# A change to a kernel

A Trainium2 kernel in raw Bass. Each change is traced through the code before it is run; then its result is given, and at the end why.

## The inputs

The reference program's inputs, by name, type and shape:

~~~text
x: float32 [6250, 256]
src: int32 [100000]
dst: int32 [100000]
edge_attr_256: float32 [100000, 256]
edge_attr_64: float32 [100000, 64]
edge_weight: float32 [100000]
L0_gnn_W: float32 [256, 256]
L0_gnn_att_src: float32 [4, 64]
L0_gnn_att_dst: float32 [4, 64]
L0_gnn_bias: float32 [256]
L0_gnn_prelu_a: float32 [1]
L1_gnn_W1: float32 [256, 256]
L1_gnn_b1: float32 [256]
L1_gnn_W2: float32 [256, 256]
L1_gnn_b2: float32 [256]
L1_gnn_gamma: float32 [256]
L1_gnn_beta: float32 [256]
L2_gnn_W: float32 [256, 256]
L2_gnn_b: float32 [256]
L3_gnn_Wq: float32 [256, 256]
L3_gnn_bq: float32 [256]
L3_gnn_Wk: float32 [256, 256]
L3_gnn_bk: float32 [256]
L3_gnn_Wv: float32 [256, 256]
L3_gnn_bv: float32 [256]
L3_gnn_We: float32 [64, 32]
L3_gnn_be: float32 [32]
L3_gnn_Wo: float32 [256, 256]
L3_gnn_bo: float32 [256]
L3_gnn_ln1_g: float32 [256]
L3_gnn_ln1_b: float32 [256]
L3_gnn_ln2_g: float32 [256]
L3_gnn_ln2_b: float32 [256]
L3_gnn_W1: float32 [256, 1024]
L3_gnn_b1: float32 [1024]
L3_gnn_W2: float32 [1024, 256]
L3_gnn_b2: float32 [256]
L3_gnn_alpha: float32 [1]
L3_gnn_beta: float32 [1]
~~~

## The kernel

This version passes the check below. Parts that the changes do not touch are left out, as marked.

~~~python
import numpy as np
from contextlib import ExitStack, contextmanager
import concourse.bass as bass
from concourse import mybir
F32 = mybir.dt.float32
I32 = mybir.dt.int32
BF16 = mybir.dt.bfloat16
ALU = mybir.AluOpType
ACT = mybir.ActivationFunctionType
AX = mybir.AxisListType
P = 128
N = 6250
E = 100000
D = 256
NODE_TILES = -(-N // P)
# ... lines 16 to 18 left out
SPARE_ROW = NODE_TILES * P
GROUP = 4
RING = 4
STEPS = -(-(EDGE_TILES + NODE_TILES - 1) // (GROUP * RING)) * GROUP * RING
PASSES = STEPS // (GROUP * RING)
SEL_TILES = 7
IDX_ROWS = SEL_TILES * P
EA_TILES = STEPS - (NODE_TILES - 1)
# ... lines 27 to 36 left out
    def sem(name):
        held.append(nc.alloc_semaphore(name=name))
        return held[-1]
# ... lines 40 to 43 left out
class Chain:
    def __init__(self, eng, sem, base=0):
        self.eng, self.sem, self.base, self.n = eng, sem, base, 0
    def tick(self, ins):
        ins.then_inc(self.sem, 1)
        self.n += 1
        return ins
    def wait(self):
        self.eng.wait_ge(self.sem, self.base + self.n)
    def then(self, ins):
        self.tick(ins)
        self.wait()
def long_loop(eng, start, end):
    return eng.bass.Fori(start, end, engines=bass.OrderedEngineSet([eng.engine]), hint_back_edge=True)
# ... lines 58 to 66 left out
def wait_if_any(eng, sem, count):
    if not isinstance(count, int) or count > 0:
        eng.wait_ge(sem, count)
def one_ahead(eng, nc, table, top, ahead, now, depth=1):
    def one_pass(it, last):
        steps = None
        if table is not None:
            steps = load_indices(nc, eng, table, it * (RING * GROUP), RING * GROUP, top)
        for q in range(RING):
# ... lines 76 to 79 left out
            now(it, q, steps)
# ... lines 81 to 86 left out
def load_indices(nc, eng, row, at, count, top):
    _, values = nc.values_load_multi_w_load_instructions(
        row[0:1, bass.ds(at, count)], engines=[eng.engine], min_val=0, max_val=top,
        skip_runtime_bounds_check_because="step tables are built in range by prepare()")
# ... lines 91 to 93 left out
def allocate(nc, ctx):
    k = Shared()
    def sb(name, shape, dt=F32):
        return ctx.enter_context(nc.sbuf_tensor(name, shape, dt))
    def dram(name, shape, dt=F32):
        return nc.dram_tensor(name, shape, dt, kind="Internal").ap()
    k.lane = sb("lane", [P, 1])
    k.iota = sb("iota", [P, P])
    k.ident = sb("ident", [P, P])
    k.src_idx = sb("src_idx", [P, STEPS], I32)
# ... lines 104 to 106 left out
    k.weight = sb("weight", [P, STEPS])
    k.first_gap = sb("first_gap", [P, STEPS], BF16)
    k.last_gap = sb("last_gap", [P, STEPS], BF16)
# ... lines 110 to 115 stand in the diff
    k.rows_dloc = dram("rows_dloc", (STEPS, P), BF16)
    k.rows_stop = dram("rows_stop", (STEPS, P + 1))
    k.rows_link = dram("rows_link", (4, STEPS))
# ... lines 119 to 132 left out
def staged(stages, unrolled=False):
    def loop(eng):
        def one_pass(it):
            for b in range(PAIRS):
                for lag, run in stages:
                    if b >= lag:
                        if not (isinstance(it, int) and it == NODE_PASSES):
                            run(it, b - lag)
                    elif not (isinstance(it, int) and it == 0):
# ... lines 142 to 152 left out
def transpose_pair(pe, psum_bank, rows, ident, halves=2):
    for t in range(2):
        for h in range(halves):
            at = (t * halves + h) * P
            ins = pe.transpose(psum_bank[:, at:at + P], rows[:, t, h * P:(h + 1) * P], ident)
    return ins
def prepare(nc, k, src, dst, weight, gcn_bias, x_cols, w, att_src, att_dst, bias):
    with ExitStack() as ctx:
        def sb(name, shape, dt=F32):
            return ctx.enter_context(nc.sbuf_tensor(name, shape, dt))
        sem = ctx.enter_context(semaphores(nc))
        raw = sb("p_raw", [P, 2, SEL_TILES, P], I32)
# ... lines 165 to 167 left out
        step_i32 = sb("p_step_i32", [P, STEPS], I32)
        lane_i32 = sb("p_lane_i32", [P, 1], I32)
        step = sb("p_step", [P, STEPS])
        ones = sb("p_ones", [P, P])
        bound = sb("p_bound", [P, NODE_TILES])
        below = sb("p_below", [P, SEL_TILES, NODE_TILES])
        last = sb("p_last", [NODE_TILES, 1])
        left = sb("p_left", [NODE_TILES, STEPS])
        jrow = sb("p_jrow", [P, STEPS])
        irow = sb("p_irow", [P, STEPS])
        jcol = sb("p_jcol", [P, SEL_TILES])
        lanes = sb("p_lanes", [P, SEL_TILES])
        select = spare[:, 0:SEL_TILES * STEPS].rearrange("p (c s) -> p c s", c=SEL_TILES)
# ... lines 181 to 186 left out
        zero = sb("p_zero", [P, D])
        bias_row = sb("p_bias", [P, D])
        key = sb("p_key", [P, STEPS + 1])
# ... lines 190 to 195 stand in the diff
        link = sb("p_link", [1, 4, STEPS])
        ps = k.psum
        iotas, loaded, dve_done = sem("p_iotas"), sem("p_loaded"), sem("p_dve")
# ... lines 199 to 226 left out
        def tiles_near(lo, hi):
            return range(max(0, lo - (NODE_TILES - 1)) // P, min(hi - 1, EA_TILES - 1) // P + 1)
        block = ctx.enter_context(nc.Block())
        NOPEN = NODE_TILES - 1
# ... lines 231 to 279 left out
        def _(act):
            act.dma_start(bias_row[:], gcn_bias.partition_broadcast(P)).then_inc(bias_landed, 16)
            act.wait_ge(bias_landed, 16)
            for half in k.gcn[1].rearrange("(h t p) d -> h p t d", h=2, p=P):
                act.dma_start(half, bias_row[:].unsqueeze(1).to_broadcast([P, NT // 2, D])).then_inc(table_out, 16)
            act.wait_ge(zeroed, 1)
            for table in k.gcn[2:]:
                for half in table.rearrange("(h t p) d -> h p t d", h=2, p=P):
                    act.dma_start(half, zero[:].unsqueeze(1).to_broadcast([P, NT // 2, D])).then_inc(table_out, 16)
            act.wait_ge(table_out, 16 * 2 * (len(k.gcn) - 1))
        @block.vector
        def _(dve):
# ... lines 292 to 304 left out
            ch.wait()
# ... lines 306 to 312 left out
            ch.wait()
            for a in range(2):
                ch.tick(dve.tensor_scalar(pick[:, a, :], ones[:], lane_is[:, a:a + 1], None, ALU.mult))
            ch.tick(dve.tensor_scalar(pick[:, 2, :], k.iota[:], 1.0, k.lane[:, 0:1], ALU.add, ALU.is_equal))
            ch.tick(dve.tensor_scalar(pick[:, 3, :], k.iota[:], float(P - 1), lane_is[:, 0:1], ALU.is_equal, ALU.mult))
            ch.tick(dve.tensor_scalar(k.anti[:], k.iota[:], k.lane[:, 0:1], float(P - 1), ALU.add, ALU.is_equal))
# ... lines 319 to 325 left out
            ch.then(dve.tensor_tensor(last[:], ps[0:NODE_TILES, 0, 0:1], k.lane[0:NODE_TILES, :], ALU.add))
            dve.tensor_scalar(left[:], step[0:NODE_TILES, :], last[:, 0:1], None, ALU.is_gt).then_inc(left_ready, 1)
# ... lines 328 to 336 left out
            ch.tick(dve.tensor_copy(jrow[:, 0:HALF], ps[:, 1, 0:HALF]))
            ch.tick(dve.tensor_copy(jrow[:, HALF:STEPS], ps[:, 2, 0:HALF]))
            ch.wait()
            ch.then(dve.tensor_tensor(irow[:], step[:], jrow[:], ALU.subtract))
            for c in range(SEL_TILES):
                ins = dve.tensor_scalar(select[:, c, :], irow[:], lanes[:, c:c + 1], None, ALU.is_equal)
            ins.then_inc(select_ready, 1)
            ch.tick(dve.tensor_copy(k.step_j[:], jrow[0:1, :]))
            ch.tick(dve.tensor_copy(k.step_i[:], irow[0:1, :]))
            ch.tick(dve.tensor_tensor(k.keep[:, 1:STEPS], jrow[:, 1:STEPS], jrow[:, 0:STEPS - 1], ALU.is_equal))
            dve.wait_ge(jcol_ready, 1)
            ch.tick(dve.tensor_scalar(jcol[:, 0:SEL_TILES - 1], ps[:, 7, 0:SEL_TILES - 1], float(P), None, ALU.mult))
            ch.then(dve.tensor_scalar(jcol[0:LAST_ROWS, SEL_TILES - 1:SEL_TILES],
                                      ps[0:LAST_ROWS, 7, SEL_TILES - 1:SEL_TILES], float(P), None, ALU.mult))
            dve.sem_inc(jcol_taken, 1)
            dve.wait_ge(slots_ready, 1)
            for h in range(2):
                at = slice(h * HALF, (h + 1) * HALF)
                ch.tick(dve.tensor_copy(k.src_idx[:, at], ps[:, h, 0:HALF]))
                ch.tick(dve.tensor_copy(k.src[:, at], ps[:, h, 0:HALF]))
                ch.tick(dve.scalar_tensor_tensor(out=k.dloc[:, at], in0=jrow[:, at], scalar=-float(P),
                                                   in1=ps[:, 2 + h, 0:HALF], op0=ALU.mult, op1=ALU.add))
                ch.tick(dve.tensor_copy(k.weight[:, at], ps[:, 4 + h, 0:HALF]))
                ch.tick(dve.tensor_copy(key[:, at], ps[:, 2 + h, 0:HALF]))
            ch.wait()
            ch.tick(dve.tensor_scalar(k.first_gap[:], k.dloc[:], 0.0, -BIG, ALU.is_lt, ALU.mult))
            ch.then(dve.tensor_scalar(k.last_gap[:], k.dloc[:], float(P - 1), -BIG, ALU.is_gt, ALU.mult))
# ... lines 364 to 367 left out
            for h in range(2):
                at = slice(h * HALF, (h + 1) * HALF)
                ch.tick(dve.tensor_tensor(k.first_gap[:, at], key[:, at], ps[:, h, 0:HALF], ALU.not_equal))
                ch.tick(dve.tensor_tensor(k.last_gap[:, at], key[:, at], ps[:, 2 + h, 0:HALF], ALU.not_equal))
                ch.tick(dve.tensor_tensor(k.is_last[:, at], key[:, at], ps[:, 4 + h, 0:HALF], ALU.not_equal))
                for a in range(2):
                    ch.tick(dve.tensor_copy(ends[:, a, at], ps[0:1, 2 * a + h, 0:HALF]))
            ch.wait()
            dve.sem_inc(h_ready, BANKS)
            for c in range(SEL_TILES):
                rows = P if c < SEL_TILES - 1 else LAST_ROWS
                dve.wait_ge(rows_ready, c + 1)
                bank = ps[0:rows, 6 + c % 2, 0:2 * P]
# ... lines 381 to 383 left out
                ch.wait()
                dve.sem_inc(rows_out, 1)
            def mask_dlocs():
                ch.tick(dve.tensor_copy(flat(dloc16[:]), flat(dlocbuf[:])))
                ch.tick(dve.tensor_scalar(flat(mask[:]), flat(dlocbuf[:]), 0.0, -BIG, ALU.is_lt, ALU.mult))
                ch.then(dve.tensor_scalar(flat(above[:]), flat(dlocbuf[:]), float(P - 1), -BIG, ALU.is_gt, ALU.mult))
                dve.sem_inc(mask_ready, 1)
            def mask_keys():
                ch.then(dve.tensor_tensor(flat(mask[:]), flat(mask[:]), flat(above[:]), ALU.add))
                ch.then(dve.tensor_tensor(key_rows[:], rowbuf[:, :, 1, :], mask[:], ALU.add))
            def find_stops():
# ... lines 395 to 397 left out
            def scale_gaps():
# ... lines 399 to 401 left out
            def scale_joints():
                ch.tick(dve.tensor_scalar(joint[:, 1:STEPS], joint[:, 1:STEPS], -BIG, None, ALU.mult))
                ch.then(dve.tensor_tensor(ends[:, 0, :], ends[:, 0, :], ends[:, 1, :], ALU.not_equal))
            def scale_ends():
                ch.then(dve.tensor_scalar(ends[:, 0, :], ends[:, 0, :], -BIG, None, ALU.mult))
                ch.tick(dve.tensor_tensor(link[:, 0, :], ends[:, 0, :], joint[:, 0:STEPS], ALU.min))
            def link_back():
                ch.tick(dve.tensor_tensor(link[:, 1, :], ends[:, 0, ::-1], joint[:, STEPS:0:-1], ALU.min))
                ch.tick(dve.tensor_copy(link[:, 2, :], joint[:, 0:STEPS]))
# ... lines 411 to 417 stand in the diff
                wait_if_any(dve, stored[b], it * 16)
                hp = sums(it, b)
                dve.tensor_copy(k.att[:, bass.ds(2 * m, 2), :], hp[:, :, D:WC]).then_inc(parts, 1)
# ... lines 421 to 423 left out
            for it in range(2):
                for b in range(PAIRS):
                    take_pair(it, b)
                    if it * PAIRS + b < len(late_tables):
                        late_tables[it * PAIRS + b]()
            with dve.Fori(2, NODE_PASSES) as it:
                for b in range(PAIRS):
                    take_pair(it, b)
# ... lines 432 to 437 stand in the diff
        @block.tensor
        def _(pe):
            pe.sem_inc(h_done, CREDIT)
            pe.wait_ge(below_ready, 1)
            for c in range(SEL_TILES):
                ins = pe.matmul(ps[0:NODE_TILES, 0, 0:1], below[:, c, :], ones[:, 0:1],
# ... lines 444 to 446 left out
            for h in range(2):
                ins = pe.matmul(ps[:, 1 + h, 0:HALF], ones[0:NOPEN, :], left[0:NOPEN, h * HALF:(h + 1) * HALF],
                                start=True, stop=True)
            ins.then_inc(j_ready, 1)
            for c in range(SEL_TILES):
                rows = P if c < SEL_TILES - 1 else LAST_ROWS
                ins = pe.matmul(ps[0:rows, 7, c:c + 1], left[0:NOPEN, c * P:c * P + rows], ones[0:NOPEN, 0:1],
# ... lines 454 to 456 left out
            for a in range(3):
                for h in range(4):
                    near = tiles_near(h * QUARTER, (h + 1) * QUARTER)
                    for c in near:
                        ins = pe.matmul(ps[:, 2 * a + h // 2, h % 2 * QUARTER:(h % 2 + 1) * QUARTER], tiles[:, c, a, :],
                                        select[:, c, h * QUARTER:(h + 1) * QUARTER],
                                        start=(c == near[0]), stop=(c == near[-1]))
            ins.then_inc(slots_ready, 1)
            def rows_of(b):
                rows = P if b < SEL_TILES - 1 else LAST_ROWS
                near = tiles_near(b * P, b * P + rows)
                for c in near:
                    ins = pe.matmul(ps[0:rows, 6 + b % 2, 0:2 * P], select[:, c, b * P:b * P + rows],
# ... lines 470 to 476 left out
            for h in range(2):
                at = slice(h * HALF, (h + 1) * HALF)
                for a in range(2):
                    pe.matmul(ps[:, 2 * a + h, 0:HALF], pick[:, a, :], key[:, at], start=True, stop=True)
                pe.matmul(ps[:, 4 + h, 0:HALF], pick[:, 2, :], key[:, at], start=True, stop=False)
                ins = pe.matmul(ps[:, 4 + h, 0:HALF], pick[:, 3, :], key[:, h * HALF + 1:(h + 1) * HALF + 1],
# ... lines 483 to 489 left out
            for it in passes(pe, NODE_PASSES):
                for b in range(PAIRS):
                    m = it * PAIRS + b
                    pe.wait_ge(x_landed[b], (it + 1) * 16)
                    pe.wait_ge(h_ready, bank_free(m, b))
                    for t in range(2):
                        for h in range(2):
# ... lines 497 to 502 stand in the diff
    BLOCKS = STEPS // SB
    GB = SB // GROUP
# ... lines 505 to 509 left out
    with ExitStack() as ctx:
        def sb(name, shape, dt=F32):
            return ctx.enter_context(nc.sbuf_tensor(name, shape, dt))
        sem = ctx.enter_context(semaphores(nc))
        idx = [sb(f"e0_idx{u}", [P, SB], I32) for u in range(2)]
# ... lines 515 to 532 left out
        idx_ready, passed = sem("e0_idx_ready"), sem("e0_passed")
# ... lines 534 to 536 left out
        (spread_ready, looked_up, logit_ready, turned, local_ready, ends_ready, links_ready, step_ready, shrink_ready,
         back_ready, arg_ready, weight_ready, weighed, half_weighed, onehot_ready, summed, added, chain, cleared, half_cleared) = (
             sem(f"e0_{n}") for n in (
                 "spread_ready", "looked_up", "logit_ready", "turned", "local_ready", "ends_ready", "links_ready",
                 "step_ready", "shrink_ready", "back_ready", "arg_ready", "weight_ready", "weighed", "half_weighed", "onehot_ready",
                 "summed", "added", "chain", "cleared", "half_cleared"))
# ... lines 543 to 546 left out
        def _(sp):
            sp.wait_ge(cleared, SETUP)
            for it in ends_apart(sp, ROUNDS):
                for u in range(2):
# ... lines 551 to 555 left out
                    for a in range(2):
                        at = n * SB if a == 0 else (STEPS - SB) - n * SB
                        for to, row, lo in ((join, a, 1), (gap, 2 + a, 0)):
                            sp.dma_start(to[u][0:1, a, :, lo:lo + SB],
                                         k.rows_link[row:row + 1, bass.ds(at, SB)].unsqueeze(1)
                                         .to_broadcast([1, H, SB])).then_inc(tables_landed[u], 16)
# ... lines 562 to 567 left out
        def _(pool):
            pool.memset(k.acc[:, NT // 2:NT, :], 0.0).then_inc(half_cleared, 1)
            for it in ends_apart(pool, ROUNDS):
                for u in range(2):
                    n = it * 2 + u
                    pool.wait_ge(idx_ready, n + 1)
                    for q in range(GB):
                        pool.wait_ge(summed, n * SB + (q + 1) * GROUP)
# ... lines 576 to 581 left out
        def _(act):
            for u in range(2):
                act.copy(idx[u][:], k.src_idx[:, u * SB:(u + 1) * SB]).then_inc(idx_ready, 1)
# ... lines 585 to 591 left out
            for it in ends_apart(act, ROUNDS):
                for u in range(2):
                    n = it * 2 + u
                    start = isinstance(it, int) and it == 0 and u == 0
                    for q in range(GB):
# ... lines 597 to 600 left out
                        if q == 3 and not (isinstance(it, int) and it == ROUNDS - 1):
                            act.wait_ge(gathered[u], (it + 1) * (16 * SB))
                            act.copy(idx[u][:], k.src_idx[:, bass.ds((n + 2) * SB, SB)]).then_inc(idx_ready, 1)
# ... lines 604 to 614 left out
        def _(pe):
            pe.sem_inc(summed, 2 * SB)
# ... lines 617 to 628 left out
            def add_up(n, u, q):
# ... lines 630 to 632 left out
                for s in range(GROUP):
                    pe.wait_ge(added, n * NADD + q * GROUP + s + (3 if q else 1))
                    pe.matmul(k.psum[:, s, 0:W], onehot[q % 2][:, s, :], rows[u][:, q * GROUP + s, :],
                              start=True, stop=True).then_inc(summed, 1)
# ... lines 637 to 673 left out
        def _(dve):
# ... lines 675 to 683 left out
            setup.wait()
# ... lines 685 to 696 left out
            def mark(n, q):
                wait_if_any(dve, summed, n * SB + (q - 1) * GROUP + 2 * SB)
# ... lines 699 to 707 left out
            def rescale(n, j):
                at = k.acc[:, bass.ds(j, 1), :].rearrange("p o w -> p (o w)")
                dve.wait_ge(added, n * NADD + GROUP)
                dve.tensor_tensor(at[:, 0:D].rearrange("p (h c) -> p h c", h=H),
                                  at[:, 0:D].rearrange("p (h c) -> p h c", h=H),
                                  scale[:].unsqueeze(2).to_broadcast([P, H, D // H]), ALU.mult).then_inc(added, 1)
                dve.tensor_tensor(at[:, D:D + H], at[:, D:D + H], scale[:], ALU.mult).then_inc(added, 1)
            def add_group(n, q, js):
                for s in range(GROUP):
                    st = q * GROUP + s
                    dve.wait_ge(summed, n * SB + st + 1 + 2 * SB)
# ... lines 719 to 749 left out
            def find_top(n, u, ch):
                dve.wait_ge(back_ready, n + 1)
                steps = bass.ds(n * SB, SB)
# ... lines 753 to 821 left out
def norm_stats(dve, ch, value, stats, mean_var, var_ready):
    for t in range(2):
        ch.tick(dve.bn_stats(stats[:, t, :], value[:, t, :]))
    ch.wait()
# ... lines 826 to 828 left out
        ins = dve.bn_aggr(mean_var[:, t, :], stats[:, t, :])
    ins.then_inc(var_ready, 1)
def norm_apply(dve, ch, out, value, mean_var, std):
# ... lines 832 to 835 left out
    ch.wait()
def norm_scale(dve, ch, mean_var, std, shift):
    ch.then(dve.reciprocal(std[:], std[:]))
    ch.then(dve.scalar_tensor_tensor(out=shift[:], in0=mean_var[:, :, 0], scalar=-1.0, in1=std[:],
                                     op0=ALU.mult, op1=ALU.mult))
def norm_rows(act, out, value, std, shift):
    for t in range(2):
        ins = act.activation(out[:, t, :], value[:, t, :], ACT.Identity, bias=shift[:, t:t + 1], scale=std[:, t:t + 1])
    return ins
def gat_finish(nc, k, x, slope):
    H = 4
    with ExitStack() as ctx:
        def sb(name, shape, dt=F32):
            return ctx.enter_context(nc.sbuf_tensor(name, shape, dt))
        sem = ctx.enter_context(semaphores(nc))
# ... lines 851 to 870 left out
        summed, below_ready = sem("n1_summed"), sem("n1_below_ready")
# ... lines 872 to 894 left out
        def _(act):
# ... lines 896 to 919 left out
            def fall(it, b):
                act.wait_ge(summed, it * PAIRS + b + 1)
# ... lines 922 to 924 left out
        def _(dve):
# ... lines 926 to 928 left out
            ch.then(dve.memset(k.acc[:, NODE_TILES:NT, :], 0.0))
            maxima, weights = (k.acc[:, :, D + a * H:D + (a + 1) * H] for a in (1, 0))
            flag = k.acc[:, :, D + 2 * H:D + 2 * H + 1].to_broadcast([P, NT, H])
# ... lines 932 to 949 left out
            def weigh_sums(it, b):
# ... lines 951 to 953 left out
                for t in range(2):
                    a = scaled[:, bass.ds(2 * m + t, 1), :].rearrange("p o h -> p (o h)")
                    ch.tick(dve.tensor_tensor(
                        y[b][:, t].rearrange("p (h c) -> p h c", h=H),
                        k.acc[:, bass.ds(2 * m + t, 1), 0:D].rearrange("p o (h c) -> p (o h) c", h=H),
                        a.unsqueeze(2).to_broadcast([P, H, D // H]), ALU.mult))
            def combine(it, b):
# ... lines 961 to 964 left out
                ch.wait()
                ch.then(dve.tensor_tensor(y[b][:], y[b][:], hin[b][:], ALU.add))
                dve.sem_inc(summed, 1)
                ch.tick(dve.scalar_tensor_tensor(out=xin[b][:], in0=y[b][:], scalar=0.0, in1=xin[b][:],
                                                 op0=ALU.max, op1=ALU.add))
                assert ch.n == 4
            def bend(it, b):
# ... lines 972 to 975 left out
                ch.wait()
# ... lines 977 to 979 left out
                assert ch.n == 8
            def scale(it, b):
# ... lines 982 to 986 left out
                assert ch.n == 2
            staged([(1, weigh_sums), (1, combine), (2, scale), (1, bend)])(dve)
def gin_edges(nc, k, src_cols, edge_attr):
    ROUND = 10
    BATCH = 5
# ... lines 992 to 998 stand in the diff
            return ctx.enter_context(nc.sbuf_tensor(name, shape, dt))
        sem = ctx.enter_context(semaphores(nc))
        tile_src = sb("g_tile_src", [P, TILE_COLS], I32)
        idx = sb("g_idx", [P, BATCHES * BATCH * GROUP], I32)
        rows = sb("g_rows", [P, RING_TILES, D])
        attr = [sb(f"g_attr{a}", [P, GROUP, D]) for a in range(BATCH)]
        onehot = [sb(f"g_onehot{b}", [P, GROUP, P]) for b in range(2)]
        turns = sb("g_turns", [1, STEPS])
        slot_at, part_at, base_at = (sb(f"g_{n}", [1, STEPS], I32) for n in ("slot_at", "part_at", "base_at"))
        zero16 = sb("g_zero16", [1, 2 * D], BF16)
        gathered = [sem(f"g_gathered{q}") for q in range(ROUND)]
        attr_landed = [sem(f"g_attr_landed{a}") for a in range(BATCH)]
        src_landed, slots_ready, slot_chain, idx_ready, passed, moved, added, msg_ready = (
            sem(f"g_{n}") for n in ("src_landed", "slots_ready", "slot_chain", "idx_ready", "passed", "moved", "added",
                                    "msg_ready"))
        onehot_ready, summed, stepped = (sem(f"g_{n}") for n in ("onehot_ready", "summed", "stepped"))
# ... lines 1015 to 1024 left out
        class Group:
            def __init__(self, r, h, q):
                if q >= ROUND:
                    r, h, q = r + 1, h * -1 + 1, q - ROUND
                self.r, self.q, self.g = r, q, r * ROUND + q
                self.slot = h * (ROUND * GROUP) + q * GROUP
                self.has_tiles = not isinstance(r, int) or self.g < TILE_GROUPS
                self.live = not isinstance(r, int) or self.g < GROUPS
# ... lines 1033 to 1035 left out
        def _(sp):
            sp.dma_start(tile_src[:], src_cols).then_inc(src_landed, 16)
            def load(r, q):
                g = r * ROUND + q
                wait_if_any(sp, moved, g - BATCH + 1)
                sp.dma_start(attr[q % BATCH][:], edge_attr[bass.ds(g * (GROUP * P), GROUP * P), :]
                             .rearrange("(s p) d -> p s d", p=P)).then_inc(attr_landed[q % BATCH], 16)
            for r in ends_apart(sp, 20):
                for q in range(ROUND):
                    if not isinstance(r, int) or r * ROUND + q < TILE_GROUPS:
                        load(r, q)
        @block.gpsimd
        def _(pool):
            def gather(t, n):
# ... lines 1050 to 1056 stand in the diff
                                            bass.IndirectOffsetOnAxis(ap=idx[:, s:s + 1], axis=0)
                                            ).then_inc(gathered[n % ROUND], 16)
            for t in ends_apart(pool, 10):
                for n in range(2 * ROUND):
                    if not isinstance(t, int) or t * (2 * ROUND) + n < TILE_GROUPS:
                        gather(t, n)
        @block.scalar
        def _(act):
            act.sem_inc(msg_ready, RING)
            act.wait_ge(src_landed, 16)
            act.copy(idx[:], tile_src[:, 0:BATCHES * BATCH * GROUP]).then_inc(idx_ready, BATCHES)
            def move_group(at):
                act.wait_ge(attr_landed[at.q % BATCH], (at.r * 2 + at.q // BATCH + 1) * 16)
                act.wait_ge(added, at.g + 1)
                act.copy(flat(k.psum[:, 4 + 2 * (at.q % 2):6 + 2 * (at.q % 2), :]), flat(attr[at.q % BATCH][:])
# ... lines 1072 to 1075 left out
            def next_index(r, h, u):
                for q in range(u * BATCH, (u + 1) * BATCH):
                    act.wait_ge(gathered[q], (r + 1) * (16 * GROUP))
                act.copy(idx[:, bass.ds(h * (ROUND * GROUP) + u * (BATCH * GROUP), BATCH * GROUP)],
                         tile_src[:, bass.ds((r + 2) * (ROUND * GROUP) + u * (BATCH * GROUP), BATCH * GROUP)]
                         ).then_inc(idx_ready, 1)
# ... lines 1082 to 1084 left out
            for r, h in walk(act):
                for q in range(ROUND):
# ... lines 1087 to 1092 left out
                    if q % BATCH == BATCH - 1 and (not isinstance(r, int)
                                                   or ((r + 2) * ROUND + q) * GROUP < EA_TILES):
                        next_index(r, h, q // BATCH)
        @block.vector
        def _(dve):
# ... lines 1098 to 1101 left out
            ch.then(dve.tensor_scalar(turns[:], k.step_i[:], float(RING_TILES), None, ALU.is_ge))
            for n in range(2, -(-EA_TILES // RING_TILES)):
                ch.then(dve.scalar_tensor_tensor(out=turns[:], in0=k.step_i[:], scalar=float(n * RING_TILES),
                                                 in1=turns[:], op0=ALU.is_ge, op1=ALU.add))
            dve.scalar_tensor_tensor(out=slot_at[:], in0=turns[:], scalar=-float(RING_TILES), in1=k.step_i[:],
# ... lines 1107 to 1109 left out
            ch.then(dve.tensor_scalar(by_group(base_at), by_group(k.step_j)[:, :, 0:1].to_broadcast([1, GROUPS, GROUP]),
                                      float(NT - GROUP), None, ALU.min))
            ch.then(dve.tensor_tensor(part_at[:], k.step_j[:], base_at[:], ALU.subtract))
            odd = part_at[:].rearrange("o (g b s) -> o g b s", b=2, s=GROUP)[:, :, 1, :]
            dve.tensor_scalar(odd, odd, float(GROUP), None, ALU.add).then_inc(slots_ready, 1)
            def mark(at):
                dve.wait_ge(summed, at.g + 1)
# ... lines 1117 to 1122 left out
            def sum_group(at, j):
                dve.wait_ge(summed, at.g + 1 + 2)
# ... lines 1125 to 1130 left out
            for r, h in walk(dve):
                for q in range(ROUND):
# ... lines 1133 to 1142 left out
        def _(pe):
            pe.sem_inc(summed, 2)
            pe.wait_ge(slots_ready, 2)
            for r, h in walk(pe):
                for q in range(ROUND):
# ... lines 1148 to 1166 left out
                    ins.then_inc(summed, 1)
# ... lines 1168 to 1173 left out
def gin_nodes(nc, k, w1, b1, w2, b2, gamma, beta, w_next):
    with ExitStack() as ctx:
        def sb(name, shape, dt=F32):
            return ctx.enter_context(nc.sbuf_tensor(name, shape, dt))
        sem = ctx.enter_context(semaphores(nc))
# ... lines 1179 to 1268 left out
        def _(pe):
# ... lines 1270 to 1276 left out
            def turn_z(it, b):
                m = it * PAIRS + b
                pe.wait_ge(z_copied, m + 1)
                turn_pair(pe, k.psum[:, Z_BANK], k.acc[:, 2 * m:2 * m + 2, 0:D], k.ident[:]).then_inc(z_turned, 1)
# ... lines 1281 to 1295 left out
            def turn_out(it, b):
# ... lines 1297 to 1299 left out
                turn_pair(pe, k.psum[:, OUT_BANK], out[b], k.ident[:]).then_inc(out_turned, 1)
# ... lines 1301 to 1307 left out
        def _(dve):
# ... lines 1309 to 1313 left out
            def residual(it, b):
# ... lines 1315 to 1325 left out
                assert ch.n == 5
            def inner_norm(it, b):
# ... lines 1328 to 1334 left out
                ch.wait()
# ... lines 1336 to 1339 left out
                ch.wait()
                norm_stats(dve, ch, y[b], stats[b], mean_var[b], var_ready)
                assert ch.n == 8
            def out_scale(it, b):
# ... lines 1344 to 1348 left out
                assert ch.n == 2
            staged([(4, out_scale), (3, inner_norm), (2, residual)])(dve)
def gcn_edges(nc, k, edge_feat, we):
# ... lines 1352 to 1354 left out
    with ExitStack() as ctx:
        def sb(name, shape, dt=F32):
            return ctx.enter_context(nc.sbuf_tensor(name, shape, dt))
        sem = ctx.enter_context(semaphores(nc))
# ... lines 1359 to 1368 left out
        irow = spare[:, 0:STEPS]
        spare = spare[:, STEPS:]
        away, again, row_i = (spare[:, n * STEPS:(n + 1) * STEPS] for n in range(3))
# ... lines 1372 to 1375 left out
        earlier = sb("c_earlier", [P, P])
        before = [sb(f"c_before{b}", [P, GROUP]) for b in range(2)]
        shift = [sb(f"c_shift{q}", [P, GROUP]) for q in range(RING)]
# ... lines 1379 to 1388 stand in the diff
        feat_landed = [sem(f"c_feat_landed{q}") for q in range(RING)]
        rows_stored = [sem(f"c_rows_stored{q}") for q in range(RING)]
        rows_done, rows_copied = sem("c_rows_done"), sem("c_rows_copied")
        ROWS_BANK, BEHIND, TABLE_BANK = 6, 3, 2
        srow_landed = [sem(f"c_srow_landed{q}") for q in range(RING)]
        scattered = [sem(f"c_scattered{a}") for a in range(GROUP)]
        setup, chain, tables, passed = sem("c_setup"), sem("c_chain"), sem("c_tables"), sem("c_passed")
# ... lines 1396 to 1402 stand in the diff
        def _(sp):
            sp.dma_start(we_sb[:], we).then_inc(we_landed, 16)
            def load_feat(g, q):
# ... lines 1406 to 1414 left out
            for it in passes(sp, PASSES):
                for q in range(RING):
# ... lines 1417 to 1422 left out
                    if not isinstance(it, int) or q >= BEHIND:
# ... lines 1424 to 1429 left out
        def _(dve):
# ... lines 1431 to 1436 left out
            ch.tick(dve.tensor_scalar(away, k.src[:], -1.0, float(SPARE_ROW), ALU.mult, ALU.add))
            ch.then(dve.tensor_scalar(earlier[:], k.iota[:], k.lane[:, 0:1], None, ALU.is_lt))
            ch.then(dve.tensor_scalar(away, away, k.lane[:, 0:1], None, ALU.add))
            assert ch.n == FIRST
            def build(it, q):
# ... lines 1442 to 1447 left out
                for s in range(GROUP):
# ... lines 1449 to 1451 left out
                    ch.tick(dve.scalar_tensor_tensor(
                        out=dump[b][:, s, :], in0=srow[q][:, s, :], scalar=k.src[:, bass.ds(st, 1)],
                        in1=earlier[:], op0=ALU.is_equal, op1=ALU.mult, accum_out=before[b][:, s:s + 1]))
                ch.wait()
                dve.sem_inc(built, 1)
                ch.tick(dve.scalar_tensor_tensor(out=shift[q][:], in0=before[b][:], scalar=0.5,
                                                 in1=away[:, bass.ds(g * GROUP, GROUP)],
                                                 op0=ALU.is_gt, op1=ALU.mult))
# ... lines 1460 to 1484 stand in the diff
                dve.wait_ge(passed, g * GROUP + GROUP)
                dve.wait_ge(spread, g + 1 + 2)
                for s in range(GROUP):
# ... lines 1488 to 1493 left out
                    dve.scalar_tensor_tensor(
                        out=to, in0=to, scalar=again[:, bass.ds(st, 1)],
# ... lines 1496 to 1514 left out
        def _(pe):
# ... lines 1516 to 1518 left out
            for n in range(2):
                ins = pe.matmul(k.psum[:, TABLE_BANK + n, 0:HALF], k.ones_row[:], row_i[:, n * HALF:(n + 1) * HALF],
# ... lines 1521 to 1524 left out
            def mix_group(it, q):
# ... lines 1526 to 1534 left out
                pe.wait_ge(rows_copied, g + 1)
                for s in range(GROUP):
                    ins = pe.matmul(k.psum[:, ROWS_BANK + b, s * HEAD_D:(s + 1) * HEAD_D], feat[q][:, s, :], we_sb[:],
# ... lines 1538 to 1549 stand in the diff
                pe.wait_ge(mix_ready, g + 1 + 2)
                wait_if_any(pe, accumulated, (g - 1) * (2 * GROUP) + 2)
                for s in range(GROUP):
# ... lines 1553 to 1557 left out
            one_ahead(pe, nc, k.step_j, NODE_TILES - 1, mix_group, spread_group)
        @block.scalar
        def _(act):
            act.sem_inc(mix_ready, 2)
            act.sem_inc(rows_copied, 2)
            for n in range(4):
                part = SLOTS_KEPT // 4
                act.activation(update[:, n * part:(n + 1) * part, :].rearrange("p t (h l) -> p (t h) l", h=2),
                               k.iota[:].unsqueeze(1).to_broadcast([P, 2 * part, P]), ACT.Copy, scale=0.0
# ... lines 1567 to 1578 left out
        def _(pool):
            for q in range(RING):
                ins = pool.memset(feat[q][EDGE_D:EDGE_D + 1, :, :], 1.0)
# ... lines 1582 to 1590 stand in the diff
                    pool.wait_ge(accumulated, done[q])
                    for a in range(GROUP):
                        at = lap_at + q * GROUP + a
# ... lines 1594 to 1604 left out
def gcn_nodes(nc, k, gamma, beta, wq, wk, wv, bqkv):
    with ExitStack() as ctx:
        def sb(name, shape, dt=F32):
            return ctx.enter_context(nc.sbuf_tensor(name, shape, dt))
        sem = ctx.enter_context(semaphores(nc))
# ... lines 1610 to 1694 left out
        def _(pe):
# ... lines 1696 to 1708 left out
            def turn_xn(it, b):
# ... lines 1710 to 1712 left out
                turn_pair(pe, k.psum[:, b % BANKS], xn[b], k.ident[:]).then_inc(turned, 1)
# ... lines 1714 to 1727 left out
        def _(dve):
# ... lines 1729 to 1735 left out
            ch.wait()
# ... lines 1737 to 1740 left out
            ch.wait()
# ... lines 1742 to 1784 left out
def att_edges(nc, k):
    H = 8
    DH = D // H
    SB = P // H
    BLOCKS = STEPS // SB
    GB = SB // GROUP
    GROUPS = BLOCKS * GB
# ... lines 1792 to 1798 left out
    WEIGH, SUM, ADD = 6, 7, 8
# ... lines 1800 to 1803 left out
    with ExitStack() as ctx:
        def sb(name, shape, dt=F32):
            return ctx.enter_context(nc.sbuf_tensor(name, shape, dt))
        sem = ctx.enter_context(semaphores(nc))
# ... lines 1808 to 1814 left out
        one, minus_lane = sb("s3_one", [P, 1]), sb("s3_minus_lane", [P, 1])
# ... lines 1816 to 1822 left out
        select = sb("s3_select", [4, 4, P])
        limit = sb("s3_limit", [2, 1])
# ... lines 1825 to 1879 left out
        def _(sp):
# ... lines 1881 to 1889 left out
            def load_tables(at):
                wait_if_any(sp, back_ready, at.n)
                sp.dma_start(stop[:], k.rows_stop[bass.ds(at.n * SB, SB), :].unsqueeze(0)
                             .to_broadcast([H, SB, P + 1])).then_inc(tables_landed, 16)
                for a in range(2):
                    begin = at.n * SB if a == 0 else (STEPS - SB) - at.n * SB
                    for to, row, lo in ((join, a, 1), (gap, 2 + a, 0)):
                        sp.dma_start(to[a:a + 1, :, lo:lo + SB],
                                     k.rows_link[row:row + 1, bass.ds(begin, SB)].unsqueeze(1)
                                     .to_broadcast([1, H, SB])).then_inc(tables_landed, 16)
# ... lines 1900 to 1911 left out
        def _(pool):
            def gather(at):
                if at.q == 0:
                    pool.wait_ge(idx_ready, at.n + 1)
                wait_if_any(pool, summed, (at.g - HOLD + 1) * GROUP)
# ... lines 1917 to 1937 left out
        def _(act):
            act.wait_ge(cleared, SETUP)
            for u in range(2):
                act.copy(idx[u][:], k.src_idx[:, u * SB:(u + 1) * SB]).then_inc(idx_ready, 1)
# ... lines 1942 to 1962 left out
            def mark(at):
                wait_if_any(act, summed, (at.g - 1) * GROUP)
# ... lines 1965 to 1983 left out
            def next_index(at):
                wait_if_any(act, reduced, (at.n - 2) * GB)
                act.copy(idx[at.u][:], k.src_idx[:, bass.ds(at.n * SB, SB)]).then_inc(idx_ready, 1)
# ... lines 1987 to 2011 left out
        def _(pe):
# ... lines 2013 to 2022 left out
            def add_up(at):
# ... lines 2024 to 2027 left out
                for s in range(GROUP):
# ... lines 2029 to 2032 left out
                    pe.matmul(k.psum[:, s, 0:W], onehot[at.b][:, s, :], rows[at.u][:, at.q * GROUP + s, D:SLOT],
                              start=True, stop=True).then_inc(summed, 1)
            def turn(at):
                pe.wait_ge(logit_ready, at.n + 1)
                pe.transpose(link[:, 0:P], logit[at.u][:].rearrange("p h s -> p (h s)"), k.ident[:]).then_inc(turned, 1)
# ... lines 2038 to 2042 left out
            def hand_back(at):
                pe.wait_ge(far_ready, at.n + 1)
                steps = bass.ds(at.n * SB, SB)
# ... lines 2046 to 2056 left out
            for n in periods(pe):
                for q in range(GB):
                    done = block_before(n, 1)
# ... lines 2060 to 2070 left out
        def _(dve):
# ... lines 2072 to 2084 left out
            ch.wait()
# ... lines 2086 to 2093 left out
            def add_features(at):
# ... lines 2095 to 2097 left out
                dve.tensor_tensor(to, to, ep.unsqueeze(2).to_broadcast([P, GROUP, H, DH]), ALU.add).then_inc(ep_added, 1)
# ... lines 2099 to 2121 left out
            def carry_on(at):
                dve.wait_ge(ends_ready, at.n + 1)
                dve.tensor_scalar(ends_in[:, :, 0], far[:, :, SB], limit[:, 0:1], None, ALU.min).then_inc(far_chain, 1)
# ... lines 2125 to 2149 left out
            def rescale(at, j):
# ... lines 2151 to 2153 left out
                dve.tensor_tensor(to[:, 0:D].rearrange("p (h c) -> p h c", h=H),
                                  to[:, 0:D].rearrange("p (h c) -> p h c", h=H),
                                  scale.unsqueeze(2).to_broadcast([P, H, DH]), ALU.mult).then_inc(added, 1)
                dve.tensor_tensor(to[:, D:W], to[:, D:W], scale, ALU.mult).then_inc(added, 1)
            def add_step(at, s, j):
# ... lines 2159 to 2161 left out
                dve.wait_ge(summed, at.g * GROUP + s + 1)
# ... lines 2163 to 2166 left out
            for n in periods(dve):
                for q in range(GB):
                    at, done, sums = Group(n, q), block_before(n, 1), Group(n, q, -ADD)
# ... lines 2170 to 2203 left out
def att_nodes(nc, k, wo, w1, w2, b1, rows, mixes, out_dram):
# ... lines 2205 to 2207 left out
    with ExitStack() as ctx:
        def sb(name, shape, dt=F32):
            return ctx.enter_context(nc.sbuf_tensor(name, shape, dt))
        sem = ctx.enter_context(semaphores(nc))
# ... lines 2212 to 2303 left out
        def _(pe):
# ... lines 2305 to 2329 left out
            def turn_avg(it, b):
# ... lines 2331 to 2333 left out
                turn_pair(pe, k.psum[:, AVG_BANK], avg[b % 3], k.ident[:]).then_inc(avg_turned, 1)
# ... lines 2335 to 2344 left out
            def turn_xn(it, b):
# ... lines 2346 to 2348 left out
                turn_pair(pe, k.psum[:, XN_BANK], y[b], k.ident[:]).then_inc(xn_turned, 1)
# ... lines 2350 to 2470 left out
~~~

## The check

Each version is built for the chip and then run in the instruction-level simulator with its race detector on. The run must end, and the outputs must be finite and agree with the reference within bounds. A version can fail by a data race, a semaphore race, a deadlock, NaN or inf, wrong values, a read of memory that it has not written, or a refusal by the build. The simulator fills memory that was never written with NaN and refuses most reads of bytes that still belong to an earlier tile. The race detector takes semaphore waits and drains, with what follows from them, as order. Queue order serves between TensorE's matmuls and transposes, except in the row-tile case below; on another engine it does not order a compute instruction's write after an earlier compute instruction's read, whatever the distance. It also counts as data races, when nothing orders them, two engines on one PSUM bank and 32-partition quadrant, reads included; two matmuls from different row tiles of one tiling mode into one bank and quadrant; and two Pool instructions in which different Q7 cores both read or both write the same 16 partitions, the cores being counted from each operand's start partition. A wait on an engine's compute instruction covers its earlier compute instructions. Most reads of SBUF or PSUM bytes last written under another tensor's name are refused, padding included.

## Change 1, to the kernel above

~~~diff
--- before.py
+++ after.py
@@ -110,6 +110,7 @@
     k.ones_row = sb("ones_row", [1, P])
     k.step_j = sb("step_j", [1, STEPS], I32)
     k.step_i = sb("step_i", [1, STEPS], I32)
+    k.steps_until, k.groups_until = (sb(f"{n}_until", [1, 2 * P], I32) for n in ("steps", "groups"))
     k.psum = ctx.enter_context(nc.psum_tensor("psum", [P, 8, 512], F32))
     k.ones16 = sb("ones16", [1, P], BF16)
     k.rows_src = dram("rows_src", (STEPS, P))
@@ -190,6 +191,8 @@
         key_rows = sb("p_key_rows", [P, SEL_TILES, P])
         stop = sb("p_stop", [P, SEL_TILES, P + 1])
         lane_is = sb("p_lane_is", [P, 2])
+        limit, until = sb("p_limit", [P, 2]), sb("p_until", [P, 4])
+        until_ready, until_turned = sem("p_until_ready"), sem("p_until_turned")
         pick = sb("p_pick", [P, 4, P])
         ends = sb("p_ends", [1, 2, STEPS])
         joint = sb("p_joint", [1, STEPS + 1])
@@ -411,7 +414,25 @@
             def link_joints():
                 ch.then(dve.tensor_copy(link[:, 3, :], joint[:, STEPS:0:-1]))
                 dve.sem_inc(link_ready, 1)
-            late_tables = (mask_dlocs, mask_keys, find_stops, scale_gaps, scale_joints, scale_ends, link_back, link_joints)
+            def count_steps():
+                for n in range(2):
+                    ch.tick(dve.tensor_scalar(limit[:, n:n + 1], k.lane[:], float(GROUP),
+                                              float(GROUP - 1 + n * GROUP * P), ALU.mult, ALU.add))
+                ch.wait()
+                for n in range(2):
+                    ch.then(dve.scalar_tensor_tensor(out=select[:, 0, :], in0=irow[:], scalar=limit[:, n:n + 1],
+                                                     in1=ones[:, 0:1].to_broadcast([P, STEPS]), op0=ALU.is_le,
+                                                     op1=ALU.mult, accum_out=until[:, n:n + 1]))
+            def count_groups():
+                starts = irow[:].rearrange("p (g s) -> p g s", s=GROUP)[:, :, 0]
+                for n in range(2):
+                    ch.then(dve.scalar_tensor_tensor(out=select[:, 0, 0:STEPS // GROUP], in0=starts,
+                                                     scalar=limit[:, n:n + 1],
+                                                     in1=ones[:, 0:1].to_broadcast([P, STEPS // GROUP]), op0=ALU.is_le,
+                                                     op1=ALU.mult, accum_out=until[:, 2 + n:3 + n]))
+                dve.sem_inc(until_ready, 1)
+            late_tables = (mask_dlocs, mask_keys, find_stops, scale_gaps, scale_joints, scale_ends, link_back, link_joints,
+                           count_steps, count_groups)
             def take_pair(it, b):
                 m = it * PAIRS + b
                 dve.wait_ge(h_done, m + 1 + CREDIT)
@@ -432,6 +453,9 @@
             ch = Chain(dve, parts, NT // 2)
             ch.wait()
             ch.then(dve.tensor_copy(k.att16[:, :, :, 0], k.att[:, :, 4:8]))
+            dve.wait_ge(until_turned, 1)
+            dve.tensor_scalar(k.steps_until[:], ps[0:1, 0, 0:2 * P], 2.0, 2.0, ALU.mult, ALU.add)
+            dve.tensor_scalar(k.groups_until[:], ps[0:1, 0, 2 * P:4 * P], 2.0, None, ALU.add)
             ch.then(dve.tensor_tensor(rest[:], k.att[:, :, 4:8], k.att16[:, :, :, 0], ALU.subtract))
             ch.then(dve.tensor_copy(k.att16[:, :, :, 1], rest[:]))
             ch.then(dve.tensor_tensor(k.att16[:, :, :, 2], rest[:], k.att16[:, :, :, 1], ALU.subtract))
@@ -497,6 +521,10 @@
                             ins = pe.matmul(k.psum[:, 2 + 2 * (b % BANKS) + t, 0:WC], xt[b][:, h, t * P:(t + 1) * P], wext[:, h, :],
                                             start=(h == 0), stop=(h == 1))
                     ins.then_inc(h_done, 1)
+            pe.wait_ge(until_ready, 1)
+            for n in range(4):
+                ins = pe.matmul(ps[0:1, 0, n * P:(n + 1) * P], until[:, n:n + 1], k.ident[:], start=True, stop=True)
+            ins.then_inc(until_turned, 1)
 def gat_edges(nc, k):
     H = 4
     SB = P // H
@@ -992,7 +1020,6 @@
     RING_TILES = 2 * ROUND * GROUP
     GROUPS = STEPS // GROUP
     TILE_GROUPS = EA_TILES // GROUP
-    STALE = -(-(NODE_TILES - 1) // GROUP)
     BATCHES = 2 * ROUND // BATCH
     with ExitStack() as ctx:
         def sb(name, shape, dt=F32):
@@ -1050,7 +1077,9 @@
                 g = t * (2 * ROUND) + n
                 if n % BATCH == 0:
                     pool.wait_ge(idx_ready, t * BATCHES + n // BATCH + 1)
-                wait_if_any(pool, summed, g - 2 * ROUND + STALE + 1 + 2)
+                if not isinstance(t, int) or t > 0:
+                    pool.wait_ge(summed, pool.value_load(k.groups_until[0:1, bass.ds(g - 2 * ROUND, 1)],
+                                                         min_val=1, max_val=GROUPS + 2))
                 pool.sem_inc(passed, 1)
                 for s in range(n * GROUP, (n + 1) * GROUP):
                     pool.indirect_dma_start(rows[:, s, :], None, k.x1,
@@ -1379,10 +1408,6 @@
         update = sb("c_update", [P, SLOTS_KEPT, D])
         target = sb("c_target", [P, SLOTS_KEPT], I32)
         slot_at = sb("c_slot_at", [1, STEPS], I32)
-        limit = sb("c_limit", [P, 2])
-        until = sb("c_until", [P, 2])
-        done_at = sb("c_done_at", [1, 2 * P], I32)
-        one = sb("c_one", [P, 1])
         we_sb = sb("c_we", [EDGE_D + 1, HEAD_D])
         edge_rows = [sb(f"c_edge_rows{q}", [P, GROUP * HEAD_D]) for q in range(RING)]
         we_landed, ones_ready = sem("c_we_landed"), sem("c_ones_ready")
@@ -1396,7 +1421,6 @@
         built, mixed, mix_ready, spread, accumulated = (
             sem(f"c_{n}") for n in ("built", "mixed", "mix_ready", "spread", "accumulated"))
         row_ready, row_spread, cleared = sem("c_row_ready"), sem("c_row_spread"), sem("c_cleared")
-        until_ready, until_turned, done_ready = sem("c_until_ready"), sem("c_until_turned"), sem("c_done_ready")
         block = ctx.enter_context(nc.Block())
         src_rows = k.rows_src.rearrange("(o s) l -> o (s l)", o=1)
         @block.sync
@@ -1460,25 +1484,14 @@
                 assert ch.n == OPS
             def make_tables():
                 ch = Chain(dve, tables)
-                ch.tick(dve.memset(one[:], 1.0))
                 ch.tick(dve.tensor_scalar(slot_at[:], k.step_i[:], SLOTS_KEPT - 1, None, ALU.bitwise_and))
                 dve.wait_ge(row_spread, 1)
                 for n in range(2):
                     ch.tick(dve.tensor_copy(irow[:, n * HALF:(n + 1) * HALF], k.psum[:, TABLE_BANK + n, 0:HALF]))
-                for n in range(2):
-                    ch.tick(dve.tensor_scalar(limit[:, n:n + 1], k.lane[:], float(GROUP),
-                                              float(GROUP - 1 + n * GROUP * P), ALU.mult, ALU.add))
                 ch.wait()
-                for n in range(2):
-                    ch.then(dve.scalar_tensor_tensor(out=again, in0=irow, scalar=limit[:, n:n + 1],
-                                                     in1=one[:].to_broadcast([P, STEPS]), op0=ALU.is_le, op1=ALU.mult,
-                                                     accum_out=until[:, n:n + 1]))
-                dve.sem_inc(until_ready, 1)
                 ch.tick(dve.memset(again[:, 0:1], 0.0))
                 ch.then(dve.tensor_tensor(again[:, 1:STEPS], irow[:, 1:STEPS], irow[:, 0:STEPS - 1], ALU.is_equal))
-                dve.wait_ge(until_turned, 1)
-                dve.tensor_scalar(done_at[:], k.psum[0:1, TABLE_BANK + 2, 0:2 * P], 2.0, 2.0, ALU.mult, ALU.add
-                                  ).then_inc(done_ready, 1)
+                assert ch.n == 5
             def accumulate(it, q, slots):
                 g = it * RING + q
                 dve.wait_ge(chain, (g + 1) * OPS)
@@ -1538,12 +1551,7 @@
                                     start=True, stop=True)
                 ins.then_inc(rows_done, 1)
                 if isinstance(g, int) and g == 0:
-                    pe.wait_ge(until_ready, 1)
-                    for n in range(2):
-                        ins = pe.matmul(k.psum[0:1, TABLE_BANK + 2, n * P:(n + 1) * P], until[:, n:n + 1], k.ident[:],
-                                        start=True, stop=True)
-                    ins.then_inc(until_turned, 1)
-                    pe.wait_ge(done_ready, 1)
+                    pe.wait_ge(tables, 3)
             def spread_group(it, q, j):
                 g = it * RING + q
                 b = q % 2
@@ -1582,9 +1590,8 @@
             ins.then_inc(ones_ready, 1)
             pool.wait_ge(ones_ready, 1)
             pool.sem_inc(passed, SLOTS_KEPT - GROUP)
-            pool.wait_ge(done_ready, 1)
             def scatter_pass(it, lap_at):
-                done = [pool.value_load(done_at[0:1, bass.ds(it * RING + q, 1)], min_val=GROUP, max_val=2 * STEPS + 2)
+                done = [pool.value_load(k.steps_until[0:1, bass.ds(it * RING + q, 1)], min_val=GROUP, max_val=2 * STEPS + 2)
                         for q in range(RING)]
                 for q in range(RING):
                     g = it * RING + q
~~~

### Trace

1. The diff, hunk by hunk:
 - `allocate`: `steps_until` and `groups_until`, [1, 256] int32 each.
 - `prepare` buffers: `limit` [P,2], `until` [P,4], semaphores `until_ready` and `until_turned`.
 - Vector: `count_steps` and `count_groups` join `late_tables`. They touch `select[:, 0, :]`, `irow`, `ones`.
 - Vector tail: reads PSUM bank 0 into the two tables.
 - Tensor tail: four matmuls into `ps[0:1, 0, 0:512]`.
 - `gin_edges`: `STALE` goes. The gather's wait on `summed` becomes a loaded value, and only for `t > 0`.
 - `gcn_edges`: `limit`, `until`, `done_at`, `one` and three semaphores go, `make_tables` shrinks to five ticks, PE waits on `tables` at 3, and Pool drops its `done_ready` wait and reads `k.steps_until`.

2. Sizes: NODE_TILES = 49, EDGE_TILES = 782, STEPS = 832, EA_TILES = 784, GROUPS = 208, TILE_GROUPS = 196, and the old STALE = 48/4 = 12. The permanent growth is 2 KiB per partition; `gcn_edges` gives back about 1 KiB. The total cannot be formed from the printed lines.

3. Are both late functions called? `late_tables` holds ten entries, and the loop calls `2 * PAIRS` of them. The value of PAIRS is left out; 49 tiles rounded to 50 give 25 pairs, which suits PAIRS = 5 and uses exactly ten. On that reading `until_ready` is raised.

4. Does overwriting `select[:, 0, :]` race with PE reads? PE reads `select` for the slots and in `rows_of`. The vector engine has passed `rows_ready` up to 7 before any late table, so those reads are complete. The two writes of `select[:, 0, :]` are separated by `ch.then`. `limit` is followed by `ch.wait()`, and `until` is filled by `accum_out` in all four columns before `dve.sem_inc(until_ready, 1)`. Closed.

5. Bank 0 in `prepare`: the vector engine's earlier reads there end before `dve.sem_inc(h_ready, BANKS)`, and PE now also waits `until_ready`. The node loop writes banks 2 and up. The vector reads follow `pe` through `until_turned`. Four matmuls with `start=True` share a bank in disjoint columns; the Trainium skill's PSUM page says that `first_mm` clears bits and not data, so the earlier columns survive. The following `ch.then` covers the two table writes. No conflict appears.

6. Values: `until[p, n]` counts steps with tile index at most 4(128n+p)+3, as the removed code did, and `steps_until` is 2·count+2 as before. `groups_until[x]` is the number of step groups whose first tile is at most 4x+3, plus the PE credit of 2. For x = 175 the index is below 256 and the value at most 210 = GROUPS+2, inside the bound. A step group that reads tile group x has a first tile at most 4x+3, so the count covers every reader of the overwritten slots. Reuse of `rows` itself is protected.

7. `gcn_edges`: the ticks are `slot_at` 1, the copies out of banks 2 and 3 at 2 and 3, the memset 4, and `again` 5. PE's `pe.wait_ge(tables, 3)` covers both PSUM reads before PE reuses those banks. The vector engine needs only `row_spread`, raised by PE earlier. Pool reads `k.steps_until` from an earlier block. That hunk holds.

8. What else did the removed `wait_if_any(pool, summed, g - 2 * ROUND + STALE + 1 + 2)` order? With numbers it is `summed >= g - 5`. It also applied at t = 0: g = 10 waited for 5, g = 15 for 10, g = 19 for 14. With PE's `pe.sem_inc(summed, 2)`, the value 5 at g = 10 means three step groups summed, which needs the earliest gathered rows. The new guard `not isinstance(t, int) or t > 0` drops all of these for g = 0..19.

9. Which semaphore do those gathers raise? `.then_inc(gathered[n % ROUND], 16)` with ROUND = 10. Gathers n = 0 and n = 10 share `gathered[0]`, n = 1 and n = 11 share `gathered[1]`, and so on. Each group issues four DMAs, 64 in total. The consumer printed is `act.wait_ge(gathered[q], (r + 1) * (16 * GROUP))`: for r = 0, q = 0 it waits for 64.

10. Can group 10's gather be in flight before group 0's has landed? Pool at n = 10 waits `idx_ready >= 3`. Scalar raises `idx_ready` by BATCHES = 4 at once with the initial copy, so that passes immediately. The `summed` wait is skipped at t = 0. `pool.sem_inc(passed, 1)` waits for nothing. So Pool issues all 80 DMAs of groups 0 to 19 back to back, and on `gathered[0]` eight DMAs with 128 increments can be outstanding.

11. Does queue order rescue it? All are issued from one Pool queue. The Trainium skill's DMA page says nothing orders DMAs across the 16 engines, and that a wait on a semaphore shared by two DMAs in flight can pass on the later one's early completions. The wait for 64 on `gathered[0]` can therefore be met by increments of group 10 while part of group 0 is outstanding. That would let `next_index` overwrite `idx` still in use, and let a reader take rows that have not landed.

12. Does it recur later? For g = 30, the new wait uses x = 10 and guarantees only count(10) step groups, at least 11, whereas group 20 must have landed. The old wait was 25, that is 23 step groups (0 to 22). By `idx_ready`, batch g = 30 needs `next_index` for r = 1, q 0..4, which waits `gathered[q] >= 128`, groups 0 and 10 only. Group 20 on the same semaphore may still be open. Middle trips therefore keep the ambiguity wherever j has advanced little.

13. Does an unseen wait stand between? The printed context gives the whole of `gather` from the `idx_ready` wait to the DMA, with Pool's loop around it; no other Pool wait exists there. The remaining consumer of `gathered` is left out, but the printed `next_index` wait is enough.

14. Weighing: `prepare` and `gcn_edges` hold, space stays unproved, and no cycle of waits appears. The old margin of STALE kept gathers ten groups apart from sharing a semaphore in flight; the new exact wait guards only slot reuse. The ambiguity exists on every schedule from the first lap, so the forecast is a semaphore race on `gathered[q]`, met before any wrong value or stale read.

Verdict before the run: it fails with a semaphore race (chance of passing: 9 in 100).

### Result

The version failed with a semaphore race.

~~~text
SemaphoreRace: Pool (I-9987) increments semaphore 100:g_gathered0 from 64 to 80 and is not ordered after DVE (I-11571)'s wait for it >= 64, which can be met by Pool (I-9855) (incremented it to 16), Pool (I-9858) (incremented it to 32), Pool (I-9861) (incremented it to 48), Pool (I-9864) (incremented it to 64) and also by Pool (I-9858) (incremented it to 32), Pool (I-9861) (incremented it to 48), Pool (I-9864) (incremented it to 64) and this update: on hardware the wait may pass after either.
~~~

## Trying a fix

Steps 8 to 11 found it. On `g_gathered0`, I-9855 to I-9864 are the four DMAs of group 0; I-9987, from 64 to 80, belongs to group 10. Pool must see `gathered[n % ROUND]` complete through group g - 10 before issuing group g.

~~~diff
--- before.py
+++ after.py
@@ -1081,4 +1081,5 @@
                     pool.wait_ge(summed, pool.value_load(k.groups_until[0:1, bass.ds(g - 2 * ROUND, 1)],
                                                          min_val=1, max_val=GROUPS + 2))
+                wait_if_any(pool, gathered[n % ROUND], (t * 2 + n // ROUND) * (16 * GROUP))
                 pool.sem_inc(passed, 1)
                 for s in range(n * GROUP, (n + 1) * GROUP):
~~~

Group 10 now waits for 64 on `gathered[0]`, group 20 for 128, so later increments follow those that any consumer's wait counted. Earlier gathers land without help from Pool's later work, so no cycle arises. The counted `summed` wait stays and still guards slots. It asks for at most x + 13 step groups, no more than before. No memory is added. The remaining risk is a later fault in `gcn_edges`, whose waits are partly left out. Chance of passing: 84 in 100.

The patched version passed the check.

The race on `g_gathered0` is gone and no second fault showed; the patched version was not run on a chip. The patch cures the fault and keeps the counted `summed` wait. It gives up having groups g - 10 and g in flight together on one semaphore. "Pool must see" is too strong: the kernel before the change had no such wait on `gathered`; its `summed` wait gave the order. No run tested the looped passes alone.

## Why change 1 failed

The rule is the Trainium skill's DMA page's: DMAs in flight on one semaphore can satisfy a wait early, seen on trn2 as stale reads. Before the change, `g - 2 * ROUND + STALE + 1 + 2` less PE's credit of 2 left g - 7 summed step groups, 0 to g - 8. That group g - 10 had landed by then is inferred: it rests on waits of the vector and tensor engines in lines left out, and it agrees with the pass of the kernel before the change. On a chip such a wait can let stale data be read.

The trace in hindsight. The forecast was right. Steps 8 to 11 decided it, though the waiter reported is DVE, on a line left out, rather than the printed scalar wait in `next_index`. Step 3 rested on a guess at PAIRS. Step 12's looped case was not shown by the failing run, but the patched version's wait covers it through `t * 2 + n // ROUND`. The result settles the space doubt of steps 2 and 14: the failing version reached the simulator, so the build accepted its buffers.

To carry over. When a wait on a DMA-fed ring is narrowed to guard slot reuse, check whether the old wait also kept a later DMA's increments of a shared semaphore behind the increments that a wait on it counts, first lap included. DMAs that one wait counts together, such as the four of a group, may be in flight together.
